# A change to a kernel

A Trainium2 kernel in raw Bass. Each change is traced through the code before it is run; then its result is given, and at the end why.

## The inputs

From the reference program:

~~~python
kernel_name = 'mk_seq_postln_d1_jaxref_r8_8ce2a7'
~~~

The reference program's inputs, by name, type and shape:

~~~text
L0_attn_x: float32 [8, 256, 256]
L0_attn_Wq1: float32 [256, 256]
L0_attn_Wq2: float32 [256, 256]
L0_attn_Wk: float32 [256, 256]
L0_attn_Wv: float32 [256, 256]
L0_attn_Wlam: float32 [256, 16]
L0_attn_Wo: float32 [256, 256]
L0_ffn_router_weight: float32 [8, 256]
L0_ffn_sh_gate: float32 [1024, 256]
L0_ffn_sh_up: float32 [1024, 256]
L0_ffn_sh_down: float32 [256, 1024]
L0_ffn_r_gate: float32 [128, 256]
L0_ffn_r_up: float32 [128, 256]
L0_ffn_r_down: float32 [256, 128]
~~~

## The kernel

This version passes the check below. Parts that the changes do not touch are left out, as marked.

~~~python
from contextlib import ExitStack
import concourse.bass as bass
from concourse import mybir
P = 128
B, T, D = 8, 256, 256
HEADS = 16
HEAD_DIM = D // HEADS
QHEADS = 2 * HEADS
INTER, MOE_INTER, ROUTED = 1024, 128, 8
TT = T // P
DK = D // P
FF_UNITS = (INTER + MOE_INTER) // P
SHARED_UNITS = INTER // P
QK_BLOCKS = 3 * D // P
Q_BLOCKS = 2 * D // P
QK_JOBS = QK_BLOCKS // 2
BLOCK_HEADS = P // HEAD_DIM
PROJ_COLS = 4 * D + HEADS
Q_PARTS = (0, 0, 0, 1, 1, 2)
K_PARTS = (0, 1, 2, 0, 1, 0)
SLOTS = len(Q_PARTS)
K_RUNS = ((5, 1), (3, 2), (0, 3))
STACK_LOADS = SLOTS + len(K_RUNS)
STACK_ROWS = SLOTS * HEAD_DIM
MAX_PARTS = 2
GROUPS = 8
CONSTS = 5
ROUTER_STEPS = 5
NEWTON = 3
NORM_STATS_STEPS = 2 * TT + 3
LN_STEPS = NORM_STATS_STEPS + (TT + 1) * NEWTON
V_COLS = 32
RING = 3
S_UNITS = QHEADS // 4 + QHEADS // 2
T_UNITS = 3 * GROUPS
DOWN_CHUNKS = 4
QK_AT, SHARED_AT, X1T_AT, ROUTER_AT, ROUTED_AT = (5, 9, 20), (2, 7, 11, 14), 12, 16, 18
FF_LAST_MAX, FF_MAX, FF_SCORES, FF_Y0, FF_Y1, FF_YT = range(0, 1), range(1, 5), range(5, 6), range(6, 7), range(7, 8), range(8, 9)
SPLIT_AT = 3
PROJ_CHUNKS = QK_JOBS + 1
W_PROJ = PROJ_CHUNKS
W_OUT = W_PROJ + 1
W_ROUTER = W_OUT + 1
SCALE = float(HEAD_DIM) ** -0.5
NEG = -3.0e38
EPS = 1e-5
RSQRT_SEED = float(0x5F3759DF - 0x400000)
# ... lines 48 to 51 left out
ALU = mybir.AluOpType
ACT = mybir.ActivationFunctionType
AX_X = mybir.AxisListType.X
def build_layer(nc, x, xT, w_proj, w_out, w_gu, w_down, w_router, out):
    with ExitStack() as ctx:
        def sb(name, shape, dt=F32):
            return ctx.enter_context(nc.sbuf_tensor(name, shape, dt))
        def sem(name):
            return ctx.enter_context(nc.semaphore(name))
        scratch = nc.dram_tensor("qk_parts_dram", [3, HEAD_DIM, BLOCK_HEADS, QK_BLOCKS, T], BF16, kind="Internal").ap()
# ... lines 62 to 65 left out
        wr_hi, wr_lo = sb("wr_hi", [P, DK, P], F32R), sb("wr_lo", [P, DK, P], F32R)
        ident = sb("ident", [P, P])
# ... lines 68 to 89 left out
        x1T_hi, x1T_lo = sb("x1T_hi", [P, DK, T], F32R), sb("x1T_lo", [P, DK, T], F32R)
# ... lines 91 to 97 left out
        logitT = sb("logitT", [ROUTED, T])
        top8 = sb("top8", [P, TT, 8])
        comb = sb("comb", [P, 6, TT])
        z2 = sb("z2", [P, TT, D])
# ... lines 102 to 107 left out
        GU_PIECES = ((1, slice(0, gu_cols), prob_flat[:, DK * PROJ_COLS:DK * PROJ_COLS + gu_cols]),
# ... lines 109 to 111 left out
        DOWN_PIECES = ((slice(0, FF_UNITS - RING), wd_raw[:, :, :]), (slice(FF_UNITS - RING, FF_UNITS), gate_t[:, :, :]))
        W_GATE_UP = len(GU_PIECES)
        W_DOWN = W_GATE_UP + len(DOWN_PIECES)
        def proj_chunk(c):
            return slice(c * 2 * P, (c + 1) * 2 * P if c < QK_JOBS else PROJ_COLS)
        ring = [ctx.enter_context(nc.psum_tensor(f"ring{k}", [P, 512], F32)) for k in range(RING)]
        ybank = [ctx.enter_context(nc.psum_tensor(f"ybank{k}", [P, 512], F32)) for k in range(2)]
        misc = ctx.enter_context(nc.psum_tensor("misc", [P, 512], F32))
        ff = [ctx.enter_context(nc.psum_tensor(f"ff{k}", [P, 512], F32)) for k in range(2)]
# ... lines 121 to 141 left out
        gu_full, gate_th_done, gate_done, h_done, h_hi_done, h_lo_done = (sem(n) for n in ("gu_full", "gate_th_done", "gate_done", "h_done", "h_hi_done", "h_lo_done"))
        logitT_full, logitT_done, logit_full, top_done, top_exp_done = (sem(n) for n in ("logitT_full", "logitT_done", "logit_full", "top_done", "top_exp_done"))
        shared_full, routed_full, z2_shared_done, z2_done, out_done = (sem(n) for n in ("shared_full", "routed_full", "z2_shared_done", "z2_done", "out_done"))
        router_step, norm2_step = sem("router_step"), sem("norm2_step")
        ATTN_STEPS = 1 + 3 * TT + LN_STEPS
        def is_first(b):
            return isinstance(b, int) and b == 0
        def qk_bank(b, n):
            return misc if is_first(b) and n == QK_JOBS - 1 else ybank[(n + 1) % 2]
        def own_wait(eng):
            eng.sem_inc(wait_passed, 1)
        block = ctx.enter_context(nc.Block())
        @block.sync
        def _(sp):
# ... lines 156 to 161 left out
            def store_part(b, n, p):
                sp.wait_ge((qk_h_done, qk_m_done, qk_l_done)[p], b * QK_JOBS + n + 1)
                sp.dma_start(scratch[p].rearrange("d r b t -> r d b t")[:, :, 2 * n:2 * n + 2, :],
                             parts[:, p, 2 * n:2 * n + 2, :]).then_inc(parts_stored[p], 16)
            def store_parts(b, jobs):
                for n in jobs:
                    for p in range(3):
                        store_part(b, n, p)
# ... lines 170 to 178 left out
            def load_max(b):
                for p, made in enumerate((max_h_done, max_l_done)):
                    sp.wait_ge(made, b + 1)
                    sp.dma_start(q_stack[STACK_ROWS + p:STACK_ROWS + p + 1, :, :, :], max_parts[:, p, :]).then_inc(max_loaded, 16)
# ... lines 183 to 187 left out
            def store_out(b):
                sp.wait_ge(out_done, (b + 1) * TT)
                own_wait(sp)
                sp.dma_start(out[b].rearrange("(t p) d -> p t d", p=P), out_t[:, :, :]).then_inc(out_stored, 16)
            def iteration(i, has_next=True, has_last=True):
                if has_next and not is_first(i):
                    load_xt(i + 1)
                load_x(i)
                if has_next:
                    store_parts(i + 1, range(QK_JOBS - 1))
                load_max(i)
                if has_next:
                    store_parts(i + 1, range(QK_JOBS - 1, QK_JOBS))
                if is_first(i):
                    for n, (units, raw) in enumerate(DOWN_PIECES):
                        sp.dma_start(raw, w_down.rearrange("(n p) d -> p n d", p=P)[:, units, :]).then_inc(wd_loaded[n], 16)
                if has_last:
                    store_out(i - 2)
                if has_next:
                    sp.wait_ge(t_full, (i + 1) * T_UNITS)
                    for p in range(3):
                        load_stacks(i + 1, p)
# ... lines 210 to 216 left out
            sp.wait_ge(consts_made, 1)
            sp.dma_start(wr_raw[:, :, 0:ROUTED], w_router.rearrange("(k p) n -> p k n", p=P)).then_inc(wr_loaded, 16)
            for n, p in ((0, 0), (1, 0), (0, 1), (2, 0), (1, 1), (2, 1), (0, 2), (1, 2), (2, 2)):
                store_part(0, n, p)
# ... lines 221 to 234 left out
        def _(pool):
            pool.memset(z2[:, :, :], 0.0).then_inc(consts_made, 1)
            pool.wait_ge(consts_made, 1)
            pool.memset(k_stack[STACK_ROWS:STACK_ROWS + MAX_PARTS, :, :, :], 1.0).then_inc(const_step, 1)
            pool.wait_ge(const_step, 1)
            pool.memset(ident[:, :], 0.0).then_inc(const_step, 1)
            pool.memset(ident_b[:, :], 0.0).then_inc(const_step, 1)
            pool.memset(mask_b[:, :], 0.0).then_inc(const_step, 1)
# ... lines 243 to 247 left out
            pool.affine_select(out=mask_b[:, :], in_=mask_b[:, :], compare_op=ALU.is_ge, fill=NEG, base=0,
                               pattern=[[-1, P]], channel_multiplier=1).then_inc(consts_made, 1)
            pool.memset(v_ones[:, :, :, HEAD_DIM:HEAD_DIM + 1], 1.0).then_inc(consts_made, 1)
            def third_parts(b):
                if not is_first(b):
                    pool.wait_ge(parts_stored[2], b * (16 * QK_JOBS))
                for n in range(QK_JOBS):
                    pool.wait_ge(qk_m_done, b * QK_JOBS + n + 1)
                    view = "p (b t) -> p b t"
                    pool.tensor_tensor(parts[:, 2, 2 * n:2 * n + 2, :], rest[:, n, :].rearrange(view, b=2),
                                       parts[:, 1, 2 * n:2 * n + 2, :], ALU.subtract).then_inc(qk_l_done, 1)
            def split_weight(n, lo, raw, hi):
                pool.wait_ge(mlp_w_hi_done, n)
                pool.tensor_tensor(lo, raw, hi.bitcast(F32), ALU.subtract).then_inc(mlp_w_lo_done, 1)
            def h_rests(b, units):
                for n in units:
                    pool.wait_ge(h_hi_done, b * FF_UNITS + n + 1)
                    pool.tensor_tensor(h_lo[:, n, :], h_full[:, n % RING, :], h_hi[:, n, :].bitcast(F32),
                                       ALU.subtract).then_inc(h_lo_done, 1)
            def causal(b, groups):
                for g in groups:
                    first = prob[:, g % RING, 0:2, :].rearrange("p x (h q) -> p (x h) q", h=2)[:, :, 0:P]
                    last = prob[:, g % RING, 2, :].rearrange("p (h q) -> p h q", q=P)
                    for units, v in ((2, first), (3, last)):
                        pool.wait_ge(exp_done, b * T_UNITS + 3 * g + units)
                        own_wait(pool)
                        pool.affine_select(out=v, in_=v, compare_op=ALU.is_ge, fill=0.0, base=0,
                                           pattern=[[0, 4], [1, P]], channel_multiplier=-1).then_inc(causal_done, 1)
            def iteration(i, has_next, has_prev):
                if is_first(i):
                    for n, (k, cols, raw) in enumerate(GU_PIECES):
                        split_weight(n + 1, wg_lo[:, k, cols], raw, wg_hi[:, k, cols])
                if has_next:
                    third_parts(i + 1)
                last = FF_MAX[-1]
                if has_prev:
                    h_rests(i - 1, range(last))
                causal(i, range(0, 1))
                if has_prev:
                    h_rests(i - 1, range(last, last + 1))
                causal(i, range(1, GROUPS))
                if has_prev:
                    h_rests(i - 1, range(last + 1, FF_UNITS))
                if is_first(i):
                    for n, (units, raw) in enumerate(DOWN_PIECES):
                        split_weight(W_GATE_UP + n + 1, wd_lo[:, units, :], raw, wd_hi[:, units, :])
# ... lines 294 to 301 left out
        def _(act):
            def copy(o, i):
                return nc.scalar.activation(o, i, ACT.Copy)
            def split_xt(b):
                act.wait_ge(xt_loaded, (b + 1) * 16)
                copy(xt_hi[:, :, :], xt_raw[:, :, :]).then_inc(xt_hi_done, 1)
            def first_part(b, n):
                act.wait_ge(qk_full, b * QK_JOBS + n + 1)
                copy(parts[:, 0, 2 * n:2 * n + 2, :], qk_bank(b, n)[:, :].rearrange("p (b t) -> p b t", b=2)).then_inc(qk_h_done, 1)
            def second_part(b, n):
                act.wait_ge(qk_rest_done, b * QK_JOBS + n + 1)
                copy(parts[:, 1, 2 * n:2 * n + 2, :], rest[:, n, :].rearrange("p (b t) -> p b t", b=2)).then_inc(qk_m_done, 1)
            def values(b, t):
                act.wait_ge(v_full, b * TT + t + 1)
                copy(v_ones[:, t, :, 0:HEAD_DIM], ring[1 + t][:, 0:D].rearrange("p (h d) -> p h d", h=HEADS)).then_inc(v_copied, 1)
                act.activation(lam_th[:, t, :], ring[1 + t][:, D:D + HEADS], ACT.Tanh, scale=0.5).then_inc(v_done, 1)
            def max_first(b):
                act.wait_ge(maxT_full, b + 1)
                if not is_first(b):
                    act.wait_ge(max_loaded, b * (16 * MAX_PARTS))
                copy(max_parts[:, 0, :], misc[0:QHEADS, 0:T]).then_inc(max_h_done, 1)
            def exps(b, g, units=range(3)):
                for u in units:
                    act.wait_ge(t_full, b * T_UNITS + 3 * g + u + 1)
                    if u == 0 and g >= RING:
                        act.wait_ge(pv_full, b * GROUPS + g - RING + 1)
                    act.activation(prob[:, g % RING, u, :], ring[u][:, :], ACT.Exp, scale=SCALE).then_inc(exp_done, 1)
            def gate_tanh(b, n):
                act.wait_ge(gu_full, b * FF_UNITS + n + 1)
                if is_first(b) and n == 0:
                    act.wait_ge(mlp_w_lo_done, W_DOWN)
                if n >= RING:
                    act.wait_ge(h_done, b * FF_UNITS + n - RING + 1)
                act.activation(gate_t[:, n % RING, :], ff[n % 2][:, 0:T], ACT.Tanh, scale=0.5).then_inc(gate_th_done, 1)
            def h_first(b, n):
                act.wait_ge(h_done, b * FF_UNITS + n + 1)
                copy(h_hi[:, n, :], h_full[:, n % RING, :]).then_inc(h_hi_done, 1)
            def gate_tanhs(b, units):
                for n in units:
                    gate_tanh(b, n)
            def mlp_units(b, units):
                for n in units:
                    gate_tanh(b, n)
                    if n > 0:
                        h_first(b, n - 1)
            def yT_first(b):
                act.wait_ge(yT_full, b + 1)
                copy(yT_hi[:, :, :], misc[:, :].rearrange("p (k t) -> p k t", k=DK)).then_inc(yT_hi_done, 1)
            def residual(b):
                act.wait_ge(x1_done, (b + 1) * TT)
                if not is_first(b):
                    act.wait_ge(out_done, b * TT)
                copy(z2[:, :, :], x1[:, :, :]).then_inc(residual_done, 1)
            def x1T_first(b):
                act.wait_ge(x1T_full, b + 1)
                copy(x1T_hi[:, :, :], misc[:, :].rearrange("p (k t) -> p k t", k=DK)).then_inc(x1T_hi_done, 1)
            def router(b):
                act.wait_ge(logitT_full, b + 1)
                copy(logitT[:, :], ff[0][0:ROUTED, 0:T]).then_inc(logitT_done, 1)
            def router_exp(b):
                act.wait_ge(router_step, b * ROUTER_STEPS + 1)
                act.activation(comb[:, 1, :], comb[:, 0, :], ACT.Exp).then_inc(top_exp_done, 1)
            def iteration(i, has_next=True, has_prev=True):
                if has_next:
                    split_xt(i + 1)
                    for p in range(2):
                        act.wait_ge(parts_stored[p], (i + 1) * (16 * QK_JOBS))
                for u in range(S_UNITS):
                    if is_first(i) and u == QK_AT[0] + 3:
                        for n, (k, cols, raw) in enumerate(GU_PIECES):
                            split_weight(wg_hi[:, k, cols], raw, wg_loaded[n], mlp_w_hi_done)
                    if has_next:
                        if u in QK_AT:
                            first_part(i + 1, QK_AT.index(u))
                        if u - 2 in QK_AT[:-1]:
                            second_part(i + 1, QK_AT.index(u - 2))
                    if has_prev:
                        if u == X1T_AT:
                            x1T_first(i - 1)
                        if u == ROUTER_AT:
                            router(i - 1)
                max_first(i)
                if has_prev:
                    mlp_units(i - 1, FF_LAST_MAX)
                    router_exp(i - 1)
                if has_next:
                    second_part(i + 1, QK_JOBS - 1)
                if has_prev:
                    mlp_units(i - 1, FF_MAX)
                if is_first(i):
                    act.wait_ge(mlp_w_lo_done, 1)
                exps(i, 0)
                if has_prev:
                    h_first(i - 1, FF_MAX[-1])
                exps(i, 1)
                if has_prev:
                    gate_tanhs(i - 1, FF_SCORES)
                for g in range(2, GROUPS):
                    exps(i, g)
                if is_first(i):
                    for n, (units, raw) in enumerate(DOWN_PIECES):
                        split_weight(wd_hi[:, units, :], raw, wd_loaded[n], mlp_w_hi_done)
                if has_prev:
                    residual(i - 1)
                    mlp_units(i - 1, FF_Y0)
                    mlp_units(i - 1, FF_Y1)
                yT_first(i)
                if has_prev:
                    mlp_units(i - 1, FF_YT)
                if has_next:
                    for t in range(TT):
                        values(i + 1, t)
                if has_prev:
                    h_first(i - 1, FF_UNITS - 1)
            def split_weight(hi, raw, loaded, done=w_hi_done):
                act.wait_ge(loaded, 16)
                copy(hi, raw).then_inc(done, 1)
            split_xt(0)
            for c in range(QK_JOBS):
# ... lines 421 to 436 left out
                iteration(i)
            iteration(B - 1, has_next=False)
            x1T_first(B - 1)
            router(B - 1)
            mlp_units(B - 1, range(1))
            router_exp(B - 1)
            mlp_units(B - 1, range(1, FF_UNITS))
# ... lines 444 to 446 left out
        def _(pe):
            def product(o, lhs_hi, lhs_lo, rhs_hi, rhs_lo, first, last):
                pe.matmul(o, lhs_lo, rhs_hi, start=first, stop=False)
                pe.matmul(o, lhs_hi, rhs_lo, start=False, stop=False)
                return pe.matmul(o, lhs_hi, rhs_hi, start=False, stop=last)
            def qk_job(b, n):
                if n == 0:
                    pe.wait_ge(xt_hi_done, b + 1)
                    pe.wait_ge(xt_lo_done, b + 1)
                if is_first(b):
                    pe.wait_ge(w_hi_done, n + 1)
                    pe.wait_ge(w_lo_done, n + 1)
                elif n == QK_JOBS - 1:
                    pe.wait_ge(qk_rest_done, b * QK_JOBS + 1)
                elif not isinstance(b, int) or b > 1:
                    if n == 0:
                        pe.wait_ge(y2_done, (b - 1) * TT)
                    else:
                        pe.wait_ge(z1_done, b - 1)
                for h in range(2):
                    f = slice((2 * n + h) * P, (2 * n + h + 1) * P)
                    for k in range(DK):
                        mm = product(qk_bank(b, n)[:, h * T:(h + 1) * T], wp_hi[:, k, f], wp_lo[:, k, f],
                                     xt_hi[:, k, :], xt_lo[:, k, :], k == 0, k == DK - 1)
                mm.then_inc(qk_full, 1)
            def v_job(b, t):
                q = slice(t * P, (t + 1) * P)
                w = slice(3 * D, PROJ_COLS)
                for k in range(DK):
                    mm = product(ring[1 + t][:, 0:D + HEADS], xt_hi[:, k, q], xt_lo[:, k, q], wp_hi[:, k, w], wp_lo[:, k, w],
                                 k == 0, k == DK - 1)
                mm.then_inc(v_full, 1)
            def k_head(rows, h, tokens):
                return k_stack[rows, h % BLOCK_HEADS, h // BLOCK_HEADS, tokens]
            def q_head(rows, h, tokens):
                return q_stack[rows, h % BLOCK_HEADS, h // BLOCK_HEADS, tokens]
            def q_pair(rows, n, tokens):
                h = 2 * n
                return q_stack[rows, h % BLOCK_HEADS:h % BLOCK_HEADS + 2, h // BLOCK_HEADS, tokens]
# ... lines 486 to 550 left out
            def y_jobs(b, t):
                for k, (done, full) in enumerate(((y1_done, y1_full), (y2_done, y2_full))):
                    if t == 0:
                        pe.wait_ge(yv_done, b * GROUPS + (k + 1) * (GROUPS // 2))
                        pe.wait_ge(yv_done, b * GROUPS + GROUPS - 1 + k)
                    else:
                        pe.wait_ge(done, b * TT + t)
                    for j in range(4):
                        mm = pe.transpose(ybank[k][:, j * P:(j + 1) * P], yv[:, 4 * k + j, t * P:(t + 1) * P], ident[:, :])
                    mm.then_inc(full, 1)
            def yT_job(b):
                pe.wait_ge(max_l_done, b + 1)
                for t in range(TT):
                    pe.wait_ge(y_done, b * TT + t + 1)
                    for k in range(DK):
                        mm = pe.transpose(misc[:, k * T + t * P:k * T + (t + 1) * P], y1[:, t, k * P:(k + 1) * P], ident[:, :])
                mm.then_inc(yT_full, 1)
            def wo_job(b):
                pe.wait_ge(yT_hi_done, b + 1)
                pe.wait_ge(yT_lo_done, b + 1)
                pe.wait_ge(y1_done, (b + 1) * TT)
                if is_first(b):
                    pe.wait_ge(w_hi_done, W_OUT)
                    pe.wait_ge(w_lo_done, W_OUT)
                for t in range(TT):
                    q = slice(t * P, (t + 1) * P)
                    for k in range(DK):
                        mm = product(ybank[0][:, t * D:(t + 1) * D], yT_hi[:, k, q], yT_lo[:, k, q], wo_hi[:, k, :], wo_lo[:, k, :],
                                     k == 0, k == DK - 1)
                mm.then_inc(wo_full, 1)
            def x1T_job(b):
                pe.wait_ge(yT_lo_done, b + 1)
                for t in range(TT):
                    pe.wait_ge(x1_done, b * TT + t + 1)
                    for k in range(DK):
                        mm = pe.transpose(misc[:, k * T + t * P:k * T + (t + 1) * P], x1[:, t, k * P:(k + 1) * P], ident[:, :])
                mm.then_inc(x1T_full, 1)
            def gu_units(b, units):
                for n in units:
                    if n == 0:
                        pe.wait_ge(x1T_hi_done, b + 1)
                        pe.wait_ge(x1T_lo_done, b + 1)
                        pe.wait_ge(logitT_done, b + 1)
                        pe.wait_ge(z2_done, (b + 1) * TT)
                    if n == 1:
                        pe.wait_ge(top_done, (b + 1) * TT)
                    if is_first(b) and n == 0:
                        pe.wait_ge(mlp_w_lo_done, W_GATE_UP)
                    if n > 1:
                        pe.wait_ge(h_done, b * FF_UNITS + n - 1)
                    for j in range(2):
                        f = slice((2 * n + j) * P, (2 * n + j + 1) * P)
                        for k in range(DK):
                            mm = product(ff[n % 2][:, j * T:(j + 1) * T], wg_hi[:, k, f], wg_lo[:, k, f], x1T_hi[:, k, :], x1T_lo[:, k, :],
                                         k == 0, k == DK - 1)
                    mm.then_inc(gu_full, 1)
            def router_job(b):
                pe.wait_ge(x1T_hi_done, b + 1)
                pe.wait_ge(x1T_lo_done, b + 1)
                if not is_first(b):
                    pe.wait_ge(h_done, b * FF_UNITS)
                else:
                    pe.wait_ge(w_hi_done, W_ROUTER)
                    pe.wait_ge(w_lo_done, W_ROUTER)
                for k in range(DK):
                    mm = product(ff[0][:, 0:T], wr_hi[:, k, :], wr_lo[:, k, :], x1T_hi[:, k, :], x1T_lo[:, k, :], k == 0, k == DK - 1)
                mm.then_inc(logitT_full, 1)
            def logit_job(b):
                if not is_first(b):
                    pe.wait_ge(z2_shared_done, b)
                pe.wait_ge(logitT_done, b + 1)
                own_wait(pe)
                for t in range(TT):
                    mm = pe.transpose(ff[1][:, t * ROUTED:(t + 1) * ROUTED], logitT[:, t * P:(t + 1) * P], ident[0:ROUTED, 0:ROUTED])
                mm.then_inc(logit_full, 1)
            def down(bank, t, units, first, last):
                for n in units:
                    q = slice(t * P, (t + 1) * P)
                    mm = product(bank[:, t * D:(t + 1) * D], h_hi[:, n, q], h_lo[:, n, q], wd_hi[:, n, :], wd_lo[:, n, :],
                                 n == first, n == last)
                return mm
            def shared_chunk(b, c):
                half = SHARED_UNITS * TT // DOWN_CHUNKS
                t, n = divmod(c * half, SHARED_UNITS)
                if c == 0:
                    pe.wait_ge(h_lo_done, (b + 1) * FF_UNITS)
                mm = down(ff[1], t, range(n, n + half), 0, SHARED_UNITS - 1)
                if c == DOWN_CHUNKS - 1:
                    mm.then_inc(shared_full, 1)
            def routed_job(b, last=False):
                if last:
                    pe.wait_ge(h_done, (b + 1) * FF_UNITS)
                else:
                    pe.wait_ge(logitT_done, b + 2)
                for t in range(TT):
                    mm = down(ff[0], t, range(SHARED_UNITS, FF_UNITS), SHARED_UNITS, FF_UNITS - 1)
                mm.then_inc(routed_full, 1)
            def iteration(i, has_next=True, has_prev=True, has_last=True):
                pe.wait_ge(stack_loaded, (i + 1) * (16 * STACK_LOADS))
                for u in range(S_UNITS):
                    s_unit(i, u)
                    if has_next and u in QK_AT:
                        qk_job(i + 1, QK_AT.index(u))
                    if has_last and u in SHARED_AT:
                        shared_chunk(i - 2, SHARED_AT.index(u))
                    if has_prev and u == X1T_AT:
                        x1T_job(i - 1)
                    if has_prev and u == ROUTER_AT:
                        router_job(i - 1)
                    if has_last and u == ROUTED_AT:
                        routed_job(i - 2)
                if has_prev:
                    gu_units(i - 1, FF_LAST_MAX)
                    logit_job(i - 1)
                max_job(i, has_prev)
                if has_prev:
                    gu_units(i - 1, FF_MAX)
                pe.wait_ge(max_loaded, (i + 1) * (16 * MAX_PARTS))
                for g in range(GROUPS + 2):
                    if g < GROUPS:
                        t_group(i, g)
                    if g == 0 and has_prev:
                        gu_units(i - 1, FF_SCORES)
                    if g >= 2:
                        pv_group(i, g - 2, has_next)
                y_jobs(i, 0)
                if has_prev:
                    gu_units(i - 1, FF_Y0)
                y_jobs(i, 1)
                if has_prev:
                    gu_units(i - 1, FF_Y1)
                yT_job(i)
                if has_prev:
                    gu_units(i - 1, FF_YT)
                if has_next:
                    for t in range(TT):
                        v_job(i + 1, t)
                wo_job(i)
            for n in range(QK_JOBS):
                qk_job(0, n)
# ... lines 691 to 698 left out
            with pe.Fori(2, B - 1) as i:
                iteration(i)
            iteration(B - 1, has_next=False)
            for c in range(DOWN_CHUNKS):
                shared_chunk(B - 2, c)
            x1T_job(B - 1)
            router_job(B - 1)
            routed_job(B - 2)
            gu_units(B - 1, FF_LAST_MAX)
            logit_job(B - 1)
            gu_units(B - 1, range(1, FF_UNITS))
            for c in range(DOWN_CHUNKS):
                shared_chunk(B - 1, c)
            routed_job(B - 1, last=True)
        @block.vector
        def _(dve):
            def stepper(semaphore, done):
                count = [done]
                def step(ins):
                    count[0] = count[0] + 1
                    ins.then_inc(semaphore, 1)
                def settle():
                    dve.wait_ge(semaphore, count[0])
                return step, settle
            def norm_stats(which, z, step, settle):
                stats, mv = ln_stats[:, which], ln_mv[:, which]
                half_var, r, seed = ln_t[:, which, 0, :], ln_t[:, which, 1, :], ln_i[:, which, :]
                for t in range(TT):
                    step(dve.bn_stats(stats[:, t, :], z[:, t, :]))
                settle()
                own_wait(dve)
                for t in range(TT):
                    step(dve.bn_aggr(mv[:, t, :], stats[:, t, :]))
                settle()
                step(dve.tensor_scalar(half_var, mv[:, :, 1], EPS, 0.5, ALU.add, ALU.mult))
                settle()
                step(dve.tensor_scalar(seed, half_var.bitcast(I32), 1, None, ALU.logical_shift_right))
                settle()
                step(dve.tensor_scalar(r.bitcast(I32), seed, -1.0, RSQRT_SEED, ALU.mult, ALU.add))
            def norm_newton(which, step, settle):
                half_var, r, a = ln_t[:, which, 0, :], ln_t[:, which, 1, :], ln_t[:, which, 2, :]
                settle()
                for t in range(TT):
                    step(dve.scalar_tensor_tensor(a[:, t:t + 1], r[:, t:t + 1], r[:, t:t + 1], half_var[:, t:t + 1], ALU.mult, ALU.mult))
                settle()
                step(dve.scalar_tensor_tensor(r, a, 1.5, r, ALU.subtract, ALU.mult, reverse0=True))
            def norm_apply(which, z, y, y_sem, step, settle):
                settle()
                for t in range(TT):
                    dve.tensor_scalar(y[:, t, :], z[:, t, :], ln_mv[:, which, t, 0:1], ln_t[:, which, 1, t:t + 1], ALU.subtract,
                                      ALU.mult).then_inc(y_sem, 1)
            def split_xt(b):
                dve.wait_ge(xt_hi_done, b + 1)
                dve.tensor_tensor(xt_lo[:, :, :], xt_raw[:, :, :], xt_hi[:, :, :].bitcast(F32), ALU.subtract).then_inc(xt_lo_done, 1)
            def qk_rest(b, n):
                dve.wait_ge(qk_h_done, b * QK_JOBS + n + 1)
                dve.tensor_tensor(rest[:, n, :].rearrange("p (b t) -> p b t", b=2), qk_bank(b, n)[:, :].rearrange("p (b t) -> p b t", b=2),
                                  parts[:, 0, 2 * n:2 * n + 2, :], ALU.subtract).then_inc(qk_rest_done, 1)
# ... lines 757 to 765 left out
            def max_second(b):
                dve.wait_ge(max_h_done, b + 1)
                dve.tensor_tensor(max_parts[:, 1, :], misc[0:QHEADS, 0:T], max_parts[:, 0, :], ALU.subtract).then_inc(max_l_done, 1)
            def mlp_unit(b, n):
                dve.wait_ge(gate_th_done, b * FF_UNITS + n + 1)
                dve.scalar_tensor_tensor(gate_t[:, n % RING, :], gate_t[:, n % RING, :], 1.0, ff[n % 2][:, 0:T], ALU.add,
                                         ALU.mult).then_inc(gate_done, 1)
                dve.wait_ge(gate_done, b * FF_UNITS + n + 1)
                if n >= RING:
                    dve.wait_ge(h_lo_done, b * FF_UNITS + n - RING + 1)
                dve.scalar_tensor_tensor(h_full[:, n % RING, :], gate_t[:, n % RING, :], 0.5, ff[n % 2][:, T:2 * T], ALU.mult,
                                         ALU.mult).then_inc(h_done, 1)
            def evacuate_pv(b, g):
                dve.wait_ge(pv_full, b * GROUPS + g + 1)
                dve.tensor_copy(yv[:, g, :], ybank[g % 2][:, 0:T]).then_inc(yv_done, 1)
            def normalize_y(b, t, step, settle):
                def heads(bank):
                    return bank[:, :].rearrange("p (h c) -> p h c", c=V_COLS)
                def wide(r):
                    return r.unsqueeze(2).to_broadcast([P, HEADS, HEAD_DIM])
# ... lines 786 to 792 left out
                dve.tensor_tensor(y1[:, t, :].rearrange(view, h=HEADS), heads(ybank[0])[:, :, 0:HEAD_DIM], wide(recip[:, 0, :]),
                                  ALU.mult).then_inc(y1_done, 1)
                settle()
                dve.tensor_tensor(y2[:, t, :].rearrange(view, h=HEADS), heads(ybank[1])[:, :, 0:HEAD_DIM], wide(recip[:, 2, :]),
                                  ALU.mult).then_inc(y2_done, 1)
                dve.wait_ge(y1_done, b * TT + t + 1)
                dve.wait_ge(y2_done, b * TT + t + 1)
                dve.tensor_tensor(y1[:, t, :], y1[:, t, :], y2[:, t, :], ALU.subtract).then_inc(y_done, 1)
            def yT_second(b):
                dve.wait_ge(yT_hi_done, b + 1)
                dve.tensor_tensor(yT_lo[:, :, :], misc[:, :].rearrange("p (k t) -> p k t", k=DK), yT_hi[:, :, :].bitcast(F32),
                                  ALU.subtract).then_inc(yT_lo_done, 1)
            def add_input(b):
                dve.wait_ge(wo_full, b + 1)
                dve.wait_ge(x_loaded, (b + 1) * 16)
                dve.tensor_tensor(z1[:, :, :], ybank[0][:, :].rearrange("p (t d) -> p t d", t=TT), x_in[:, :, :], ALU.add).then_inc(z1_done, 1)
                dve.wait_ge(z1_done, b + 1)
            def x1T_second(b):
                dve.wait_ge(x1T_hi_done, b + 1)
                dve.tensor_tensor(x1T_lo[:, :, :], misc[:, :].rearrange("p (k t) -> p k t", k=DK), x1T_hi[:, :, :].bitcast(F32),
                                  ALU.subtract).then_inc(x1T_lo_done, 1)
            def router_top(b, step):
                dve.wait_ge(logit_full, b + 1)
                own_wait(dve)
                for t in range(TT):
                    dve.max(top8[:, t, :], ff[1][:, t * ROUTED:(t + 1) * ROUTED]).then_inc(top_done, 1)
                dve.wait_ge(top_done, (b + 1) * TT)
                step(dve.tensor_tensor(comb[:, 0, :], top8[:, :, 1], top8[:, :, 0], ALU.subtract))
            def router_sum(b, step, settle):
                dve.wait_ge(top_exp_done, b + 1)
                step(dve.tensor_scalar(comb[:, 2, :], comb[:, 1, :], 1.0, None, ALU.add))
                settle()
                step(dve.reciprocal(comb[:, 3, :], comb[:, 2, :]))
                settle()
                step(dve.tensor_tensor(comb[:, 4, :], comb[:, 1, :], comb[:, 3, :], ALU.mult))
                settle()
                step(dve.tensor_tensor(comb[:, 5, :], comb[:, 3, :], comb[:, 4, :], ALU.add))
            def add_shared(b):
                dve.wait_ge(shared_full, b + 1)
                dve.wait_ge(residual_done, b + 1)
                dve.tensor_tensor(z2[:, :, :], ff[1][:, :].rearrange("p (t d) -> p t d", t=TT), z2[:, :, :], ALU.add).then_inc(z2_shared_done, 1)
            def add_routed(b):
                dve.wait_ge(routed_full, b + 1)
                dve.wait_ge(z2_shared_done, b + 1)
                dve.wait_ge(router_step, (b + 1) * ROUTER_STEPS)
                for t in range(TT):
                    dve.scalar_tensor_tensor(z2[:, t, :], ff[0][:, t * D:(t + 1) * D], comb[:, 5, t:t + 1], z2[:, t, :], ALU.mult,
                                             ALU.add).then_inc(z2_done, 1)
                dve.wait_ge(z2_done, (b + 2) * TT)
            def second_norm_end(b, step, settle):
                if not is_first(b):
                    dve.wait_ge(out_stored, (b + 1) * 16)
                norm_apply(1, z2, out_t, out_done, step, settle)
            def iteration(i, has_next=True, has_prev=True, has_last=True):
# ... lines 847 to 849 left out
                if has_next:
                    dve.wait_ge(qk_l_done, (i + 1) * QK_JOBS)
                if has_prev:
                    before = stepper(attn_step, i * ATTN_STEPS - LN_STEPS + NORM_STATS_STEPS)
# ... lines 854 to 877 left out
                if has_prev:
                    for n in FF_LAST_MAX:
                        mlp_unit(i - 1, n)
                if has_next:
                    qk_rest(i + 1, QK_JOBS - 1)
                if has_prev:
                    router_sum(i - 1, *router_steps)
                    for n in FF_MAX:
                        mlp_unit(i - 1, n)
                    for n in FF_SCORES:
                        mlp_unit(i - 1, n)
                for g in range(GROUPS):
                    if g == 0 and is_first(i):
                        dve.wait_ge(mlp_w_lo_done, W_GATE_UP)
                    evacuate_pv(i, g)
# ... lines 893 to 913 left out
            def split_weight(n, lo, raw, hi):
                dve.wait_ge(w_hi_done, n)
                dve.tensor_tensor(lo, raw, hi.bitcast(F32), ALU.subtract).then_inc(w_lo_done, 1)
# ... lines 917 to 928 left out
            with dve.Fori(2, B - 1) as i:
                iteration(i)
            iteration(B - 1, has_next=False)
            def last_norm(b):
                norm2 = stepper(norm2_step, b * LN_STEPS)
                norm_stats(1, z2, *norm2)
                for _ in range(NEWTON):
                    norm_newton(1, *norm2)
                second_norm_end(b, *norm2)
            first = stepper(attn_step, B * ATTN_STEPS - LN_STEPS + NORM_STATS_STEPS)
            for _ in range(NEWTON):
                norm_newton(0, *first)
            dve.wait_ge(residual_done, B - 1)
            norm_apply(0, z1, x1, x1_done, *first)
            add_shared(B - 2)
            x1T_second(B - 1)
            add_routed(B - 2)
            last_router = stepper(router_step, (B - 1) * ROUTER_STEPS)
            router_top(B - 1, last_router[0])
            mlp_unit(B - 1, 0)
            router_sum(B - 1, *last_router)
            for n in range(1, 4):
                mlp_unit(B - 1, n)
            last_norm(B - 2)
            for n in range(4, FF_UNITS):
                mlp_unit(B - 1, n)
            add_shared(B - 1)
            add_routed(B - 1)
            last_norm(B - 1)
_OUT = ((B, T, D), "float32")
def kernel(**inputs):
    import numpy as np
    import concourse.bacc as bacc
    from concourse.bass_utils import run_bass_kernel_spmd
    a = {n[len("L0_"):]: np.asarray(v) for n, v in inputs.items()}
    gate = np.concatenate([a["ffn_sh_gate"], a["ffn_r_gate"]]).reshape(FF_UNITS, 1, P, D)
    up = np.concatenate([a["ffn_sh_up"], a["ffn_r_up"]]).reshape(FF_UNITS, 1, P, D)
    arrays = {
        "x": a["attn_x"],
        "xT": a["attn_x"].transpose(0, 2, 1),
        "w_proj": np.concatenate([a["attn_Wq1"], a["attn_Wq2"], a["attn_Wk"], a["attn_Wv"], a["attn_Wlam"]], axis=1),
        "w_out": a["attn_Wo"],
        "w_gu": np.concatenate([gate, up], axis=1).reshape(2 * FF_UNITS * P, D).T,
        "w_down": np.concatenate([a["ffn_sh_down"], a["ffn_r_down"]], axis=1).T,
        "w_router": a["ffn_router_weight"].T,
    }
    arrays = {n: np.ascontiguousarray(v) for n, v in arrays.items()}
    nc = bacc.Bacc("TRN2", target_bir_lowering=False, num_devices=1)
    args = {n: nc.dram_tensor(n, v.shape, mybir.dt.from_np(v.dtype), kind="ExternalInput").ap() for n, v in arrays.items()}
    out = nc.dram_tensor("out", _OUT[0], F32, kind="ExternalOutput").ap()
    build_layer(nc, out=out, **args)
    return run_bass_kernel_spmd(nc, [arrays], core_ids=[0]).results[0]["out"]
~~~

## The check

Each version is built for the chip and then run in the instruction-level simulator with its race detector on. The run must end, and the outputs must be finite and agree with the reference within bounds. A version can fail by a data race, a semaphore race, a deadlock, NaN or inf, wrong values, a read of memory that it has not written, or a refusal by the build. The simulator fills memory that was never written with NaN and refuses most reads of bytes that still belong to an earlier tile. The race detector takes semaphore waits and drains, with what follows from them, as order. Queue order serves between TensorE's matmuls and transposes, except in the row-tile case below; on another engine it does not order a compute instruction's write after an earlier compute instruction's read, whatever the distance. It also counts as data races, when nothing orders them, two engines on one PSUM bank and 32-partition quadrant, reads included; two matmuls from different row tiles of one tiling mode into one bank and quadrant; and two Pool instructions in which different Q7 cores both read or both write the same 16 partitions, the cores being counted from each operand's start partition. A wait on an engine's compute instruction covers its earlier compute instructions. Most reads of SBUF or PSUM bytes last written under another tensor's name are refused, padding included.

## Change 1, to the kernel above

~~~diff
--- before.py
+++ after.py
@@ -34,9 +34,9 @@
 S_UNITS = QHEADS // 4 + QHEADS // 2
 T_UNITS = 3 * GROUPS
 DOWN_CHUNKS = 4
-QK_AT, SHARED_AT, X1T_AT, ROUTER_AT, ROUTED_AT = (5, 9, 20), (2, 7, 11, 14), 12, 16, 18
+QK_AT, SHARED_AT, X1T_AT, ROUTER_AT, ROUTED_AT = (9, 14, 20), (0, 2, 4, 7), 11, 16, 18
 FF_LAST_MAX, FF_MAX, FF_SCORES, FF_Y0, FF_Y1, FF_YT = range(0, 1), range(1, 5), range(5, 6), range(6, 7), range(7, 8), range(8, 9)
-SPLIT_AT = 3
+SPLIT_AT, QK_REST_AT = 5, 2
 PROJ_CHUNKS = QK_JOBS + 1
 W_PROJ = PROJ_CHUNKS
 W_OUT = W_PROJ + 1
@@ -248,10 +248,10 @@
             pool.affine_select(out=mask_b[:, :], in_=mask_b[:, :], compare_op=ALU.is_ge, fill=NEG, base=0,
                                pattern=[[-1, P]], channel_multiplier=1).then_inc(consts_made, 1)
             pool.memset(v_ones[:, :, :, HEAD_DIM:HEAD_DIM + 1], 1.0).then_inc(consts_made, 1)
-            def third_parts(b):
+            def third_parts(b, jobs=range(QK_JOBS)):
                 if not is_first(b):
                     pool.wait_ge(parts_stored[2], b * (16 * QK_JOBS))
-                for n in range(QK_JOBS):
+                for n in jobs:
                     pool.wait_ge(qk_m_done, b * QK_JOBS + n + 1)
                     view = "p (b t) -> p b t"
                     pool.tensor_tensor(parts[:, 2, 2 * n:2 * n + 2, :], rest[:, n, :].rearrange(view, b=2),
@@ -278,10 +278,12 @@
                     for n, (k, cols, raw) in enumerate(GU_PIECES):
                         split_weight(n + 1, wg_lo[:, k, cols], raw, wg_hi[:, k, cols])
                 if has_next:
-                    third_parts(i + 1)
+                    third_parts(i + 1, range(QK_JOBS - 1))
                 last = FF_MAX[-1]
                 if has_prev:
                     h_rests(i - 1, range(last))
+                if has_next:
+                    third_parts(i + 1, range(QK_JOBS - 1, QK_JOBS))
                 causal(i, range(0, 1))
                 if has_prev:
                     h_rests(i - 1, range(last, last + 1))
@@ -355,9 +357,9 @@
             def x1T_first(b):
                 act.wait_ge(x1T_full, b + 1)
                 copy(x1T_hi[:, :, :], misc[:, :].rearrange("p (k t) -> p k t", k=DK)).then_inc(x1T_hi_done, 1)
-            def router(b):
+            def router(b, bank=ff[0]):
                 act.wait_ge(logitT_full, b + 1)
-                copy(logitT[:, :], ff[0][0:ROUTED, 0:T]).then_inc(logitT_done, 1)
+                copy(logitT[:, :], bank[0:ROUTED, 0:T]).then_inc(logitT_done, 1)
             def router_exp(b):
                 act.wait_ge(router_step, b * ROUTER_STEPS + 1)
                 act.activation(comb[:, 1, :], comb[:, 0, :], ACT.Exp).then_inc(top_exp_done, 1)
@@ -384,10 +386,9 @@
                 if has_prev:
                     mlp_units(i - 1, FF_LAST_MAX)
                     router_exp(i - 1)
+                    mlp_units(i - 1, FF_MAX)
                 if has_next:
                     second_part(i + 1, QK_JOBS - 1)
-                if has_prev:
-                    mlp_units(i - 1, FF_MAX)
                 if is_first(i):
                     act.wait_ge(mlp_w_lo_done, 1)
                 exps(i, 0)
@@ -405,12 +406,13 @@
                     residual(i - 1)
                     mlp_units(i - 1, FF_Y0)
                     mlp_units(i - 1, FF_Y1)
+                if has_next:
+                    values(i + 1, 0)
                 yT_first(i)
                 if has_prev:
                     mlp_units(i - 1, FF_YT)
                 if has_next:
-                    for t in range(TT):
-                        values(i + 1, t)
+                    values(i + 1, 1)
                 if has_prev:
                     h_first(i - 1, FF_UNITS - 1)
             def split_weight(hi, raw, loaded, done=w_hi_done):
@@ -437,7 +439,7 @@
                 iteration(i)
             iteration(B - 1, has_next=False)
             x1T_first(B - 1)
-            router(B - 1)
+            router(B - 1, ybank[1])
             mlp_units(B - 1, range(1))
             router_exp(B - 1)
             mlp_units(B - 1, range(1, FF_UNITS))
@@ -604,7 +606,7 @@
                             mm = product(ff[n % 2][:, j * T:(j + 1) * T], wg_hi[:, k, f], wg_lo[:, k, f], x1T_hi[:, k, :], x1T_lo[:, k, :],
                                          k == 0, k == DK - 1)
                     mm.then_inc(gu_full, 1)
-            def router_job(b):
+            def router_job(b, bank=ff[0]):
                 pe.wait_ge(x1T_hi_done, b + 1)
                 pe.wait_ge(x1T_lo_done, b + 1)
                 if not is_first(b):
@@ -613,15 +615,15 @@
                     pe.wait_ge(w_hi_done, W_ROUTER)
                     pe.wait_ge(w_lo_done, W_ROUTER)
                 for k in range(DK):
-                    mm = product(ff[0][:, 0:T], wr_hi[:, k, :], wr_lo[:, k, :], x1T_hi[:, k, :], x1T_lo[:, k, :], k == 0, k == DK - 1)
+                    mm = product(bank[:, 0:T], wr_hi[:, k, :], wr_lo[:, k, :], x1T_hi[:, k, :], x1T_lo[:, k, :], k == 0, k == DK - 1)
                 mm.then_inc(logitT_full, 1)
-            def logit_job(b):
+            def logit_job(b, bank=ff[1]):
                 if not is_first(b):
                     pe.wait_ge(z2_shared_done, b)
                 pe.wait_ge(logitT_done, b + 1)
                 own_wait(pe)
                 for t in range(TT):
-                    mm = pe.transpose(ff[1][:, t * ROUTED:(t + 1) * ROUTED], logitT[:, t * P:(t + 1) * P], ident[0:ROUTED, 0:ROUTED])
+                    mm = pe.transpose(bank[:, t * ROUTED:(t + 1) * ROUTED], logitT[:, t * P:(t + 1) * P], ident[0:ROUTED, 0:ROUTED])
                 mm.then_inc(logit_full, 1)
             def down(bank, t, units, first, last):
                 for n in units:
@@ -629,21 +631,23 @@
                     mm = product(bank[:, t * D:(t + 1) * D], h_hi[:, n, q], h_lo[:, n, q], wd_hi[:, n, :], wd_lo[:, n, :],
                                  n == first, n == last)
                 return mm
-            def shared_chunk(b, c):
+            def shared_chunk(b, c, bank=ff[1]):
                 half = SHARED_UNITS * TT // DOWN_CHUNKS
                 t, n = divmod(c * half, SHARED_UNITS)
-                if c == 0:
+                if bank is ff[1] and c == 0:
                     pe.wait_ge(h_lo_done, (b + 1) * FF_UNITS)
-                mm = down(ff[1], t, range(n, n + half), 0, SHARED_UNITS - 1)
+                elif bank is not ff[1]:
+                    pe.wait_ge(h_lo_done, b * FF_UNITS + n + half)
+                mm = down(bank, t, range(n, n + half), 0, SHARED_UNITS - 1)
                 if c == DOWN_CHUNKS - 1:
                     mm.then_inc(shared_full, 1)
-            def routed_job(b, last=False):
-                if last:
-                    pe.wait_ge(h_done, (b + 1) * FF_UNITS)
+            def routed_job(b, bank=ff[0]):
+                if bank is ff[0]:
+                    pe.wait_ge(logitT_done, b + 2)
                 else:
-                    pe.wait_ge(logitT_done, b + 2)
-                for t in range(TT):
-                    mm = down(ff[0], t, range(SHARED_UNITS, FF_UNITS), SHARED_UNITS, FF_UNITS - 1)
+                    pe.wait_ge(h_lo_done, (b + 1) * FF_UNITS)
+                for t in range(TT):
+                    mm = down(bank, t, range(SHARED_UNITS, FF_UNITS), SHARED_UNITS, FF_UNITS - 1)
                 mm.then_inc(routed_full, 1)
             def iteration(i, has_next=True, has_prev=True, has_last=True):
                 pe.wait_ge(stack_loaded, (i + 1) * (16 * STACK_LOADS))
@@ -679,12 +683,13 @@
                 y_jobs(i, 1)
                 if has_prev:
                     gu_units(i - 1, FF_Y1)
+                if has_next:
+                    v_job(i + 1, 0)
                 yT_job(i)
                 if has_prev:
                     gu_units(i - 1, FF_YT)
                 if has_next:
-                    for t in range(TT):
-                        v_job(i + 1, t)
+                    v_job(i + 1, 1)
                 wo_job(i)
             for n in range(QK_JOBS):
                 qk_job(0, n)
@@ -699,17 +704,18 @@
             with pe.Fori(2, B - 1) as i:
                 iteration(i)
             iteration(B - 1, has_next=False)
-            for c in range(DOWN_CHUNKS):
+            for c in range(DOWN_CHUNKS - 1):
                 shared_chunk(B - 2, c)
+            routed_job(B - 2, ring[1])
             x1T_job(B - 1)
-            router_job(B - 1)
-            routed_job(B - 2)
-            gu_units(B - 1, FF_LAST_MAX)
-            logit_job(B - 1)
+            shared_chunk(B - 2, DOWN_CHUNKS - 1)
+            router_job(B - 1, ybank[1])
+            gu_units(B - 1, range(0, 1))
+            logit_job(B - 1, ybank[0])
             gu_units(B - 1, range(1, FF_UNITS))
             for c in range(DOWN_CHUNKS):
-                shared_chunk(B - 1, c)
-            routed_job(B - 1, last=True)
+                shared_chunk(B - 1, c, ring[0])
+            routed_job(B - 1, ring[2])
         @block.vector
         def _(dve):
             def stepper(semaphore, done):
@@ -811,11 +817,11 @@
                 dve.wait_ge(x1T_hi_done, b + 1)
                 dve.tensor_tensor(x1T_lo[:, :, :], misc[:, :].rearrange("p (k t) -> p k t", k=DK), x1T_hi[:, :, :].bitcast(F32),
                                   ALU.subtract).then_inc(x1T_lo_done, 1)
-            def router_top(b, step):
+            def router_top(b, step, bank=ff[1]):
                 dve.wait_ge(logit_full, b + 1)
                 own_wait(dve)
                 for t in range(TT):
-                    dve.max(top8[:, t, :], ff[1][:, t * ROUTED:(t + 1) * ROUTED]).then_inc(top_done, 1)
+                    dve.max(top8[:, t, :], bank[:, t * ROUTED:(t + 1) * ROUTED]).then_inc(top_done, 1)
                 dve.wait_ge(top_done, (b + 1) * TT)
                 step(dve.tensor_tensor(comb[:, 0, :], top8[:, :, 1], top8[:, :, 0], ALU.subtract))
             def router_sum(b, step, settle):
@@ -827,16 +833,16 @@
                 step(dve.tensor_tensor(comb[:, 4, :], comb[:, 1, :], comb[:, 3, :], ALU.mult))
                 settle()
                 step(dve.tensor_tensor(comb[:, 5, :], comb[:, 3, :], comb[:, 4, :], ALU.add))
-            def add_shared(b):
+            def add_shared(b, bank=ff[1]):
                 dve.wait_ge(shared_full, b + 1)
                 dve.wait_ge(residual_done, b + 1)
-                dve.tensor_tensor(z2[:, :, :], ff[1][:, :].rearrange("p (t d) -> p t d", t=TT), z2[:, :, :], ALU.add).then_inc(z2_shared_done, 1)
-            def add_routed(b):
+                dve.tensor_tensor(z2[:, :, :], bank[:, :].rearrange("p (t d) -> p t d", t=TT), z2[:, :, :], ALU.add).then_inc(z2_shared_done, 1)
+            def add_routed(b, bank=ff[0]):
                 dve.wait_ge(routed_full, b + 1)
                 dve.wait_ge(z2_shared_done, b + 1)
                 dve.wait_ge(router_step, (b + 1) * ROUTER_STEPS)
                 for t in range(TT):
-                    dve.scalar_tensor_tensor(z2[:, t, :], ff[0][:, t * D:(t + 1) * D], comb[:, 5, t:t + 1], z2[:, t, :], ALU.mult,
+                    dve.scalar_tensor_tensor(z2[:, t, :], bank[:, t * D:(t + 1) * D], comb[:, 5, t:t + 1], z2[:, t, :], ALU.mult,
                                              ALU.add).then_inc(z2_done, 1)
                 dve.wait_ge(z2_done, (b + 2) * TT)
             def second_norm_end(b, step, settle):
@@ -878,14 +884,15 @@
                 if has_prev:
                     for n in FF_LAST_MAX:
                         mlp_unit(i - 1, n)
-                if has_next:
-                    qk_rest(i + 1, QK_JOBS - 1)
-                if has_prev:
                     router_sum(i - 1, *router_steps)
                     for n in FF_MAX:
                         mlp_unit(i - 1, n)
+                        if has_next and n == QK_REST_AT:
+                            qk_rest(i + 1, QK_JOBS - 1)
                     for n in FF_SCORES:
                         mlp_unit(i - 1, n)
+                elif has_next:
+                    qk_rest(i + 1, QK_JOBS - 1)
                 for g in range(GROUPS):
                     if g == 0 and is_first(i):
                         dve.wait_ge(mlp_w_lo_done, W_GATE_UP)
@@ -929,32 +936,34 @@
             with dve.Fori(2, B - 1) as i:
                 iteration(i)
             iteration(B - 1, has_next=False)
-            def last_norm(b):
-                norm2 = stepper(norm2_step, b * LN_STEPS)
-                norm_stats(1, z2, *norm2)
-                for _ in range(NEWTON):
-                    norm_newton(1, *norm2)
-                second_norm_end(b, *norm2)
             first = stepper(attn_step, B * ATTN_STEPS - LN_STEPS + NORM_STATS_STEPS)
             for _ in range(NEWTON):
                 norm_newton(0, *first)
             dve.wait_ge(residual_done, B - 1)
             norm_apply(0, z1, x1, x1_done, *first)
+            x1T_second(B - 1)
             add_shared(B - 2)
-            x1T_second(B - 1)
-            add_routed(B - 2)
+            add_routed(B - 2, ring[1])
             last_router = stepper(router_step, (B - 1) * ROUTER_STEPS)
-            router_top(B - 1, last_router[0])
-            mlp_unit(B - 1, 0)
-            router_sum(B - 1, *last_router)
-            for n in range(1, 4):
+            router_top(B - 1, last_router[0], ybank[0])
+            norm2 = stepper(norm2_step, (B - 2) * LN_STEPS)
+            for n in range(FF_UNITS):
                 mlp_unit(B - 1, n)
-            last_norm(B - 2)
-            for n in range(4, FF_UNITS):
-                mlp_unit(B - 1, n)
-            add_shared(B - 1)
-            add_routed(B - 1)
-            last_norm(B - 1)
+                if n == 0:
+                    router_sum(B - 1, *last_router)
+                if n == 1:
+                    norm_stats(1, z2, *norm2)
+                if 1 < n < NEWTON + 2:
+                    norm_newton(1, *norm2)
+                if n == NEWTON + 2:
+                    second_norm_end(B - 2, *norm2)
+            add_shared(B - 1, ring[0])
+            add_routed(B - 1, ring[2])
+            norm2 = stepper(norm2_step, (B - 1) * LN_STEPS)
+            norm_stats(1, z2, *norm2)
+            for _ in range(NEWTON):
+                norm_newton(1, *norm2)
+            second_norm_end(B - 1, *norm2)
 _OUT = ((B, T, D), "float32")
 def kernel(**inputs):
     import numpy as np
~~~

### Trace

1. The diff in order.
 - Constants: QK_AT becomes (9, 14, 20), SHARED_AT (0, 2, 4, 7), X1T_AT 11, SPLIT_AT 5, and QK_REST_AT=2 is new.
 - Pool: `third_parts` is split, with job 2 after `h_rests(i - 1, range(4))`.
 - ACT: `router` takes a bank; FF_MAX moves ahead of `second_part(…, 2)`; `values(i + 1, 0)` moves ahead of `yT_first`; the tail router reads ybank[1].
 - PE: bank arguments, `v_job(i + 1, 0)` ahead of `yT_job`, and a tail with ring[0..2] and ybank[0..1].
 - DVE: bank arguments, `qk_rest` inside FF_MAX after unit 2, and a tail with the norm of B-2 interleaved with MLP units.

2. QK_AT. ACT runs `first_part` at u=9, 14, 20 and `second_part` at u=11, 16; all lie below S_UNITS = 8+16 = 24. The first-iteration weight split moves to QK_AT[0]+3 = 12, still in the loop, and `exps(0,0)` stays behind `mlp_w_lo_done >= 1`. Job 0 needs `xt_lo_done`; SPLIT_AT=5 precedes 9 as 3 preceded 5, but the DVE placement is in left-out lines (iteration, s_unit, row_max), so only printed lines count here.

3. SHARED_AT starts at u=0. Does PE wait there for work that needs a later PE instruction? Chunk 0 waits `h_lo_done >= (i-1)*9`. Unit 8 of batch i-2 is produced by `mlp_units(i - 1, FF_YT)`, the closing `h_first` and Pool's `range(last + 1, FF_UNITS)`, all in trip i-1 of their engines, fed by PE work of trip i-1. For i=2 the count is 9. The same wait covers DVE's unit 7 read of ff[1]. Chunks are half = 8*2/4 = 4 units: (t0,0-3), (t0,4-7), (t1,0-3), (t1,4-7). The later start flag clears bits only after t0 is complete.

4. X1T_AT=11. `x1T_job` writes misc after `yT_lo_done`, so DVE's yT reads are over, and it waits for `x1_done`. ACT at u=11 handles `second_part` 0 before `x1T_first`; job 0 was issued at u=9, so no printed circle arises.

5. Middle trip i=3: can moving job 2 close a circle?
 Pool does jobs 0 and 1 (qk_m_done 13 and 14), which ACT supplies at u=11 and 16. It then does rests 0-3 of batch 2. ACT's FF_MAX gives `h_first` 0-3, the last needing DVE unit 3.
 DVE does units 0, 1, 2, then `qk_rest`, whose `qk_h_done` came at u=20. It then does unit 3, which needs rest 0 (`h_lo_done` 19); Pool can give it before job 2. Unit 4 needs rest 1. ACT then does `second_part` 2, and Pool follows with job 2.
 SP stores jobs 0 and 1, runs `load_max`, then stores job 2, so `max_loaded` does not depend on job 2. PE's FF_MAX unit 4 waits for h_done of three units. Every edge points to finished or reachable work.
 Trip 0 has no previous batch and takes the `elif has_next` branch; trip B-1 skips `qk_rest`. `rest` and `parts` keep their guards: `qk_l_done` at the DVE trip start and the `parts_stored` waits.

6. Does ybank[1] still hold job 2 when attention values overwrite it? `qk_rest` sits before `evacuate_pv` on DVE, and pv_group takes `has_next`; its waits are left out. Printed lines show no PE write to ybank in FF_MAX or FF_SCORES.

7. `v_job(i + 1, 0)` before `yT_job(i)`: three possible overwrites.
 ring[1]: the exps reads must be over. `y_jobs` waits for all `yv_done`, which come after pv products that use every probability unit.
 v_ones[:, 0]: ACT's copy waits for `v_full`, which follows every pv matmul in PE order.
 lam_th[:, 0]: is DVE still reading it? `y_jobs(i, 1)` waits for `y1_done` and `y2_done` at i*2+1. The y2 product uses recip[:, 2], formed earlier for t=0, and a wait on an engine's compute instruction covers its earlier compute ones. DVE's `lam_th` read is in left-out lines; row 1 stays behind `yT_job`, which waits for both y_done. On the printed order row 0 is over.
 ACT reaches `values(i + 1, 0)` after gate units 6 and 7, and PE has issued gu unit 7 by then, so no hang.

8. Tail banks, B=8. The three ring banks were last read by ACT exps; `wo_job(7)` waits for `yT_hi_done`, an ACT instruction after those exps, so ring[1], ring[0] and ring[2] are free. ybank[1] was read by `normalize_y`; `yT_job` waited for y_done = 16. ybank[0] held the wo product, read by `add_input`; `logit_job` waits for `z2_shared_done >= 7`, a later DVE instruction. Bank, readers and writers agree: router in ybank[1], logits in ybank[0], routed(6) in ring[1], shared(7) in ring[0], routed(7) in ring[2]. The product writes fp32 within one 2 KiB bank, and ACT and DVE may read PSUM.

9. Tail order. PE runs chunks 0-2 and routed(6) on `h_lo_done` 63, then `x1T_job`, chunk 3 and the router. DVE applies x1, then `x1T_second`, `add_shared(6)`, `add_routed(6)`. Unit 0 of batch 7 waits for z2_done 16. `add_routed(6)` itself waits for (6+2)*2 = 16, so the count is offset by 2 and matches. Logits follow unit 0, `router_top` follows logits, and unit 1 waits for `top_done`. ACT does gate 0, then `router_exp`. No circle.
 Could ACT overwrite h_hi[:, 0] while batch 6 is read? Chunk 3 and routed(6) precede gu unit 0 on PE, and `h_first(7,0)` follows that `gu_full`.

10. New waits of shared(7): 63+4 = 67, then 71, then values already met; routed waits for 72. Each chunk reads only units already split. The removed `h_done` wait is subsumed by `h_lo_done`.

11. Interleaved norm. Statistics run after unit 1, Newton after units 2, 3, 4 (NEWTON+2 = 5 excluded), the end after unit 5. Steps: 7 + 3*3 = 16 = LN_STEPS, so the second stepper starts at 7*16 correctly. Does `residual(7)` overwrite z2 during this? It waits for `out_done >= 14`, given by `norm_apply(6)`. Its tail place is left out, and `add_shared(7)` waits for `residual_done` 8, which also orders the reuse of ln_mv. DVE needs no later ACT work to reach unit 5 if residual comes after the MLP units, as the order of the printed tail suggests.

12. Bank defaults are bound where `ff` already exists, and the `is` tests select the intended waits: ff[1] with c==0, and per-chunk on a bank that is not ff[1]. Every tail call passes matching banks on PE, ACT and DVE.

13. No printed fault was found. The riskiest new access is ACT's write of lam_th[:, 0] and ring[1]'s early reuse, closed by `pe.wait_ge(done, b * TT + t)` in `y_jobs` ahead of `v_job`. What remains is the left-out DVE placement around the moved unit numbers. The forecast is a pass.

Verdict before the run: it passes the check (chance of passing: 82 in 100).

### Result

The version passed the check.

## Why change 1 passed

A near version deadlocked:

~~~text
DeadlockException: Deadlock detected!
simulate(): machine quiescent with 56 timeline(s) still parked — deadlock:
  core 0 I-168: parked on SemWait { wait: SyncWait { sync_type: semaphore, id: 131, ant_name: Some("qk_m_done"), wait_mode: sem_ge_imm, wait_value: Some(9), wait_reg: None }, receive_overhead_ns: 0 }
  core 0 I-2035: parked on SemWait { wait: SyncWait { sync_type: semaphore, id: 165, ant_name: Some("h_done"), wait_mode: sem_ge_imm, wait_value: Some(4), wait_reg: None }, receive_overhead_ns: 29 }
~~~

From that version to this one:

~~~diff
--- before.py
+++ after.py
@@ -249,8 +249,8 @@
                                pattern=[[-1, P]], channel_multiplier=1).then_inc(consts_made, 1)
             pool.memset(v_ones[:, :, :, HEAD_DIM:HEAD_DIM + 1], 1.0).then_inc(consts_made, 1)
-            def third_parts(b):
+            def third_parts(b, jobs=range(QK_JOBS)):
                 if not is_first(b):
                     pool.wait_ge(parts_stored[2], b * (16 * QK_JOBS))
-                for n in range(QK_JOBS):
+                for n in jobs:
                     pool.wait_ge(qk_m_done, b * QK_JOBS + n + 1)
                     view = "p (b t) -> p b t"
@@ -279,8 +279,10 @@
                         split_weight(n + 1, wg_lo[:, k, cols], raw, wg_hi[:, k, cols])
                 if has_next:
-                    third_parts(i + 1)
+                    third_parts(i + 1, range(QK_JOBS - 1))
                 last = FF_MAX[-1]
                 if has_prev:
                     h_rests(i - 1, range(last))
+                if has_next:
+                    third_parts(i + 1, range(QK_JOBS - 1, QK_JOBS))
                 causal(i, range(0, 1))
                 if has_prev:
@@ -711,11 +713,7 @@
             gu_units(B - 1, range(0, 1))
             logit_job(B - 1, ybank[0])
-            gu_units(B - 1, range(1, 7))
-            shared_chunk(B - 1, 0, ring[0])
-            gu_units(B - 1, range(7, 8))
-            shared_chunk(B - 1, 2, ring[0])
-            gu_units(B - 1, range(8, 9))
-            shared_chunk(B - 1, 1, ring[0])
-            shared_chunk(B - 1, 3, ring[0])
+            gu_units(B - 1, range(1, FF_UNITS))
+            for c in range(DOWN_CHUNKS):
+                shared_chunk(B - 1, c, ring[0])
             routed_job(B - 1, ring[2])
         @block.vector
~~~

The easiest place to break was the ACT move. `second_part(i + 1, QK_JOBS - 1)` now follows `mlp_units(i - 1, FF_MAX)`, whose last `h_first` (unit 3) needs DVE unit 3. That unit waits `h_lo_done >= b * FF_UNITS + n - RING + 1`, which is Pool's rest 0.

The line that keeps it right is the late `third_parts(i + 1, range(QK_JOBS - 1, QK_JOBS))`, placed after `h_rests(i - 1, range(last))`. Pool therefore gives rests 0 to 3 before it waits for job 2.

The near version called `third_parts(i + 1)` for all three jobs ahead of the rests. At i=1, Pool's job 2 waits `qk_m_done >= 2*3+2+1 = 9`, the semaphore and value in I-168. SP's `store_part(2, 2, 1)` waits for the same 9, and the message does not say which of the two I-168 is. ACT supplies 9 only after `h_first(0, 3)`, which waits `h_done >= 4`. DVE unit 3 would give 4, but needs `h_lo_done >= 1` from the Pool that is parked.

I-2035's `h_done >= 4` is likely that `h_first`, or PE's gate-up unit 5, whose wait is also 4; the message does not name the engine.

The starting kernel also kept the jobs together. There ACT ran `second_part` and DVE ran `qk_rest` before FF_MAX. The rule, that in-order queues must not wait in a circle, comes from the code and the message.

On a chip. No chip run of this version is shown, and a pass in the simulator leaves that open.

The trace in hindsight. The forecast was right. Step 5 decided it: it followed Pool, ACT, DVE, PE and SP through the moved job 2, and found that Pool can give rest 0 before job 2. Its numbers recount: 13 and 14 for `qk_m_done`, and 18+3-3+1 = 19 for rest 0. Step 13 names the `lam_th` and ring[1] reuse as riskiest, while the near run points at step 5's circle. 

Steps 2, 6, 7 and 11 rest partly on left-out lines: the DVE placement of the split, pv_group, DVE's read of lam_th, and the tail place of residual(7). Step 9's offset of 2 in `z2_done` does too. The pass settles these for the simulator only.

To carry over. When an instruction is moved behind a group of ring-buffered units on one engine, check that each other in-order engine gives the ring's releases before it waits for the moved result. Count the first unit that reuses a slot.
